# A change to a kernel

A Trainium2 kernel in raw Bass. Each change is traced through the code before it is run; then its result is given, and at the end why.

## The inputs

From the reference program:

~~~python
kernel_name = 'mk_decoder_postln_d2_seqx_r8_98fb0b'
~~~

The reference program's inputs, by name, type and shape:

~~~text
x: float32 [8, 128, 512]
ctx_4096: float32 [8, 128, 512]
mask_1x1xSxS2_ff0: float32 [1, 1, 128, 128]
L0_attn_w_down: float32 [128, 512]
L0_attn_b_down: float32 [128]
L0_attn_w_up: float32 [512, 128]
L0_attn_b_up: float32 [512]
L0_attn_gate1: float32 []
L0_attn_hy_in_w: float32 [552, 128]
L0_attn_hy_conv_w: float32 [288, 1, 7]
L0_attn_hy_conv_b: float32 [288]
L0_attn_hy_dt_bias: float32 [4]
L0_attn_hy_A_log: float32 [4]
L0_attn_hy_D: float32 [4]
L0_attn_hy_fcD_w: float32 [4, 256]
L0_attn_hy_norm_w: float32 [256]
L0_attn_hy_out_w: float32 [128, 256]
L0_xattn_Wq: float32 [1536, 512]
L0_xattn_Wk: float32 [384, 512]
L0_xattn_Wv: float32 [384, 512]
L0_xattn_Wo: float32 [512, 1536]
L0_ffn_gate_w: int32 [512, 1792]
L0_ffn_gate_z: int32 [4, 1792]
L0_ffn_gate_s: float32 [4, 1792]
L0_ffn_up_w: int32 [512, 1792]
L0_ffn_up_z: int32 [4, 1792]
L0_ffn_up_s: float32 [4, 1792]
L0_ffn_down_w: int32 [1792, 512]
L0_ffn_down_z: int32 [14, 512]
L0_ffn_down_s: float32 [14, 512]
L1_attn_w_qkv: float32 [1536, 512]
L1_attn_b_qkv: float32 [1536]
L1_attn_w_out: float32 [512, 512]
L1_attn_b_out: float32 [512]
L1_xattn_Wq: float32 [4096, 512]
L1_xattn_Wk: float32 [1024, 512]
L1_xattn_Wv: float32 [1024, 512]
L1_xattn_Wo: float32 [512, 4096]
L1_xattn_q_norm_w: float32 [128]
L1_xattn_k_norm_w: float32 [128]
L1_ffn_W: float32 [512, 512]
L1_ffn_b: float32 [512]
L1_ffn_A: float32 [8, 16, 512]
L1_ffn_B: float32 [8, 512, 16]
L1_ffn_router_W: float32 [8, 512]
L1_ffn_router_b: float32 [8]
~~~

## The kernel

This version passes the check below. Parts that the changes do not touch are left out, as marked.

~~~python
import math
from contextlib import ExitStack
import numpy as np
import concourse.bass as bass
from concourse import mybir
from concourse.alu_op_type import AluOpType as ALU
FP32 = mybir.dt.float32
F32R = mybir.dt.float32r
INT32 = mybir.dt.int32
ACT = mybir.ActivationFunctionType
AX = mybir.AxisListType.X
P = 128
B, S, D = 8, 128, 512
KC = D // P
TOK = B * S
HALF = 512
# ... lines 17 to 19 left out
def raw(ap):
    return ap.bitcast(FP32)
class Memory:
    def __init__(self, sb):
        self.xtok = sb("xtok", [P, B, D])
        self.xT_hi = sb("xT_hi", [P, KC, TOK], F32R)
        self.xT_lo = sb("xT_lo", [P, KC, TOK], F32R)
        self.cT_hi = sb("cT_hi", [P, KC, TOK], F32R)
        self.cT_lo = sb("cT_lo", [P, KC, TOK], F32R)
        self.ident, self.ones = sb("ident", [P, P]), sb("ones", [P, P])
# ... lines 30 to 32 left out
        self.norm_bank = None
class Chain:
# ... lines 35 to 40 left out
    def end(self):
        assert self.n == self.per, (self.n, self.per)
def three(pe, out, a_hi, a_lo, b_hi, b_lo, first, last):
    pe.matmul(out, a_hi, b_hi, start=first, stop=False)
    pe.matmul(out, a_lo, b_hi, start=False, stop=False)
    return pe.matmul(out, a_hi, b_lo, start=False, stop=last)
# ... lines 47 to 49 left out
def norm_vector(dve, m, s, transposed=True):
    for b in range(B):
        dve.bn_stats(m.stats[:, b, :], m.xtok[:, b, :]).then_inc(s["stats"], 1)
    dve.wait_ge(s["stats"], B)
    for b in range(B):
        dve.bn_aggr(m.meanvar[:, b, :], m.stats[:, b, :]).then_inc(s["aggr"], 1)
    dve.wait_ge(s["aggr"], B)
    dve.tensor_scalar(m.var[:, :], m.meanvar[:, :, 1], LN_EPS, None, ALU.add).then_inc(s["var"], 1)
    dve.wait_ge(s["rstd"], 1)
    for b in range(B + 2):
        if b < B:
            dve.tensor_scalar(m.xtok[:, b, :], m.xtok[:, b, :], m.meanvar[:, b, 0:1], m.rstd[:, b:b + 1],
                              ALU.subtract, ALU.mult).then_inc(s["x"], 1)
        if transposed and b >= 2:
            t = b - 2
            dve.wait_ge(s["hi"], t + 1)
            dve.tensor_tensor(m.xT_lo[:, :, t * P:(t + 1) * P], m.norm_bank[t % 2][:, :].rearrange("p (c n) -> p c n", c=KC),
                              raw(m.xT_hi[:, :, t * P:(t + 1) * P]), ALU.subtract).then_inc(s["lo"], 1)
def norm_gpsimd(pool, m, s):
    pool.wait_ge(s["var"], 1)
    pool.tensor_tensor(m.rstd[:, :], m.var[:, :], m.minus_half[:, 0:B], ALU.pow).then_inc(s["rstd"], 1)
def norm_tensor(pe, m, s):
    for b in range(B):
        pe.wait_ge(s["x"], b + 1)
        if b >= 2:
            pe.wait_ge(s["lo"], b - 1)
        for c in range(KC):
            last = pe.transpose(m.norm_bank[b % 2][:, c * P:(c + 1) * P], m.xtok[:, b, c * P:(c + 1) * P], m.ident[:, :])
        last.then_inc(s["turned"], 1)
def norm_scalar(act, m, s):
    for b in range(B):
        act.wait_ge(s["turned"], b + 1)
        act.activation(m.xT_hi[:, :, b * P:(b + 1) * P], m.norm_bank[b % 2][:, :].rearrange("p (c n) -> p c n", c=KC),
                       ACT.Copy).then_inc(s["hi"], 1)
# ... lines 84 to 91 left out
def hydra_stage(nc, m, io, sem):
    with ExitStack() as ctx:
        def sb(name, shape, dt=FP32):
            return ctx.enter_context(nc.sbuf_tensor("hy_" + name, shape, dt))
        def pb(name, n=HALF):
            return ctx.enter_context(nc.psum_tensor("hy_" + name, [P, n], FP32))
# ... lines 98 to 113 left out
        gate = sb("gate", [P, 1])
# ... lines 115 to 122 left out
        sp = [sb(f"sp{i}", [P, L * 2 * NH]) for i in range(6)]
# ... lines 124 to 137 left out
        bank = [pb(f"bank{i}") for i in range(6)]
# ... lines 139 to 145 left out
        with nc.Block() as block:
            @block.sync
            def _(sp_):
# ... lines 149 to 167 left out
            def _(pool):
# ... lines 169 to 197 left out
            def _(pe):
# ... lines 199 to 264 left out
            def _(act):
# ... lines 266 to 275 left out
                with act.Fori(0, LAYERS) as i:
# ... lines 277 to 295 left out
                    for t in range(L):
                        act.wait_ge(s["y_tr"], L * i + t + 1)
                        for c in range(2):
                            act.activation(yT[:, c, t * P:(t + 1) * P], bank[2 + t % 2][:, c * P:(c + 1) * P], ACT.Copy,
                                           scale=norm_w[:, c:c + 1]).then_inc(s["y_T"], 1)
# ... lines 301 to 304 left out
            def _(dve):
# ... lines 306 to 309 left out
                pre = Chain(dve, s["alpha"])
# ... lines 311 to 317 left out
                with dve.Fori(0, LAYERS) as i:
# ... lines 319 to 371 left out
                    for t in range(L + 1):
# ... lines 373 to 379 left out
                        if t:
                            dve.wait_ge(s["y_mm"], L * i + t)
                            dve.tensor_tensor(yz[:, t - 1, :], bank[(t - 1) % 2][:, 0:DIN], z_act[:, t - 1, :], ALU.mult).then_inc(s["yz"], 1)
# ... lines 383 to 387 left out
                dve.wait_ge(ld["up"], 48)
                dve.scalar_tensor_tensor(m.xtok[:, :, :], m.xtok[:, :, :], 2.0, bc(b_up[:, :], 1, [P, B, D]), ALU.mult, ALU.add).then_inc(s["xres"], 1)
                for h in range(2):
                    cols = slice(h * HALF, (h + 1) * HALF)
                    dve.wait_ge(s["u"], 2 * LAYERS + h + 1)
                    pre.step(dve.tensor_scalar(x_mid[:, cols], x_mid[:, cols], mix[:, 0:1], None, ALU.mult))
                    dve.scalar_tensor_tensor(hm[:, cols], uT[:, cols], mix[:, 1:2], x_mid[:, cols], ALU.mult, ALU.add).then_inc(s["mixed"], 1)
                dve.wait_ge(s["xres"], 1)
                for b in range(B):
                    dve.wait_ge(s["up_mm"], b + 1)
                    dve.tensor_tensor(m.xtok[:, b, :], m.xtok[:, b, :], bank[b % 2][:, :], ALU.add).then_inc(s["resid"], 1)
def cross0_stage(nc, m, io, sem):
    G, HD, Q = 4, 96, 4
    ROW, BLOCKS = 32, 3
    FEATS = G * HD
    KEYS = 2 * P
    UNITS = Q * B
    CTX_ITEMS = B + 2 * BLOCKS
    FILLS = UNITS
    PIECES_Q, PIECES_O = KC, BLOCKS
    STEPS = UNITS + 4
    with ExitStack() as ctx:
        def sb(name, shape, dt=FP32):
            return ctx.enter_context(nc.sbuf_tensor("xa0_" + name, shape, dt))
        def pb(name, n=HALF):
            return ctx.enter_context(nc.psum_tensor("xa0_" + name, [P, n], FP32))
        SLOT = KC * FEATS
        raw_k, raw_v = (m.pre[:, n * SLOT:(n + 1) * SLOT].rearrange("p (c n) -> p c n", c=KC) for n in range(2))
        raw_q = raw_k
        raw_o = m.pre[:, SLOT:2 * SLOT].rearrange("p (j n) -> p j n", j=BLOCKS)
        wide_hi, wide_lo = (sb(n, [P, 2, SLOT], F32R) for n in ("wide_hi", "wide_lo"))
        k_hi, k_lo, v_hi, v_lo = (w[:, n, :].rearrange("p (c n) -> p c n", c=KC) for n in range(2) for w in (wide_hi, wide_lo))
        q0_hi, q0_lo = (sb(n, [P, SLOT], F32R) for n in ("q_hi", "q_lo"))
        spare_hi, spare_lo = (x[:, 0:3, :].rearrange("p c n -> p (c n)") for x in (m.cT_hi, m.cT_lo))
        out_hi, out_lo = (x[:, 2 * TOK:2 * TOK + 2 * BLOCKS * P].rearrange("p (a n) -> p a n", a=2) for x in (spare_hi, spare_lo))
        kT = sb("kT", [P, BLOCKS, B, KEYS])
        v = sb("v", [P, B, 2, FEATS])
        qT = sb("qT", [P, 2, BLOCKS, 2 * P])
        prob = sb("prob", [P, 3, Q, KEYS])
        prT = sb("prT", [P, 2 * Q, P])
        peak, total, inv = (sb(n, [P, 3, Q]) for n in ("peak", "total", "inv"))
        score = pb("score", 4 * HALF)
        score4 = score[:, :].rearrange("p (r n) -> p r n", r=4)
        turn = pb("turn", 2 * HALF)
# ... lines 432 to 438 stand in the diff
        def wq(i):
            hi, lo = (q0_hi, q0_lo) if i % 2 == 0 else (spare_hi, spare_lo)
            return [w[:, 0:SLOT].rearrange("p (c n) -> p c n", c=KC) for w in (hi, lo)]
        def wo(i):
            return [w[:, 1 - i % 2, :].rearrange("p (j n) -> p j n", j=BLOCKS) for w in (wide_hi, wide_lo)]
        def mixed(w, c):
            return w[:, c, :].rearrange("p (g j f) -> p j g f", g=G, j=BLOCKS)
        def blocks(w, c):
            return w[:, c, :].rearrange("p (j g f) -> p j g f", g=G, j=BLOCKS)
# ... lines 448 to 451 left out
        with nc.Block() as block_:
            @block_.sync
            def _(sp):
                src = io["wq0"].rearrange("(c p) (g i n) -> p c g i n", p=P, g=G, i=Q)
                out = io["wo0"].rearrange("(g i j f) n -> f g i j n", g=G, i=Q, j=BLOCKS)
                for i in range(Q):
                    if i == 0:
                        sp.wait_ge(s["k_lo"], KC)
                    else:
                        sp.wait_ge(s["split_q"], PIECES_Q * i)
                    for g in range(G):
                        sp.dma_start(raw_q[:, :, g * HD:(g + 1) * HD], src[:, :, g, i, :]).then_inc(s["ld_q"], 16)
                    if i == 0:
                        sp.wait_ge(s["v_lo"], 1)
                    else:
# ... lines 467 to 472 stand in the diff
                    one = m.ones[:, 0:1].unsqueeze(2).unsqueeze(2).to_broadcast(list(src.shape)) if len(src.shape) == 4 else \
                        bc(m.ones[:, 0:1], 2, [P, 1, src.shape[2]])
                    pool.tensor_tensor(hi, src, one, ALU.mult).then_inc(s["hi"], 1)
                    pool.wait_ge(s["hi"], n)
                    pool.tensor_tensor(lo, src, raw(hi), ALU.subtract).then_inc(done, 1)
                def split_q(i, c):
                    if c == 0:
                        pool.wait_ge(s["ld_q"], 16 * G * (i + 1))
                        if i == 1:
                            pool.wait_ge(s["pre_mm"], CTX_ITEMS)
                        if i >= 2:
                            pool.wait_ge(s["q_mm"], B * (i - 1))
                    hi, lo = wq(i)
                    split(mixed(raw_q, c), blocks(hi, c), blocks(lo, c), s["split_q"], (PIECES_Q + PIECES_O) * i + c + 1)
                def split_o(i, j):
                    if j == 0:
                        pool.wait_ge(s["ld_o"], 16 * G * (i + 1))
                        if i < 2:
                            pool.wait_ge(s["pre_mm"], CTX_ITEMS + (B if i == 0 else B + 2 * BLOCKS))
                        else:
                            pool.wait_ge(s["rows"], B * (i - 1))
                    hi, lo = wo(i)
                    split(raw_o[:, j:j + 1, :], hi[:, j:j + 1, :], lo[:, j:j + 1, :], s["split_o"],
                          (PIECES_Q + PIECES_O) * i + PIECES_Q + j + 1)
                norm_gpsimd(pool, m, n0)
                for c in range(PIECES_Q):
                    split_q(0, c)
                for j in range(PIECES_O):
                    split_o(0, j)
                for t in range(STEPS):
                    u = t - 3
                    if UNITS - B <= u < UNITS:
                        batch_rstd(pool, m, n1, u % B)
                    if t < UNITS:
                        pool.wait_ge(s["inv"], t + 1)
                        pool.tensor_tensor(prob[:, t % 3, :, :], prob[:, t % 3, :, :], bc(inv[:, t % 3, :], 2, [P, Q, KEYS]),
# ... lines 509 to 516 left out
            def _(pe):
                def keys(out, x_hi, x_lo, j, h):
                    cols = slice(h * HALF, (h + 1) * HALF)
# ... lines 520 to 522 left out
                def values_of(out, x_hi, x_lo, b):
                    cols = slice(b * P, (b + 1) * P)
# ... lines 525 to 527 left out
                def queries(f, out):
                    p = f // 2
                    i, cols = p // 4, slice(p % 4 * 2 * P, (p % 4 + 1) * 2 * P)
                    if f % (2 * 4) == 0:
                        pe.wait_ge(s["split_q"], PIECES_Q * (i + 1))
                    hi, lo = wq(i)
# ... lines 534 to 565 left out
                def scores(u):
# ... lines 567 to 573 left out
                    for j in range(BLOCKS):
                        for r in range(G):
                            part = slice(r * ROW, (r + 1) * ROW)
# ... lines 577 to 602 left out
                def out_rows(u):
                    i = u // B
                    pe.wait_ge(s["out_lo"], u + 1)
                    pe.wait_ge(s["q"], min(u + 6, FILLS))
                    if u % B == 0:
                        pe.wait_ge(s["split_o"], PIECES_O * (i + 1))
                    if u:
                        pe.wait_ge(s["add"], u)
                    hi, lo = wo(i)
                    for j in range(BLOCKS):
                        cols = slice(j * P, (j + 1) * P)
                        last = three(pe, rows[:, :], out_hi[:, u % 2, cols], out_lo[:, u % 2, cols], hi[:, j, :], lo[:, j, :],
                                     j == 0, j == BLOCKS - 1)
                    last.then_inc(s["rows"], 1)
# ... lines 617 to 641 left out
            def _(act):
# ... lines 643 to 707 left out
            def _(dve):
                dve.wait_ge(s["v_hi"], 1)
                dve.tensor_tensor(v_lo, raw_v, raw(v_hi), ALU.subtract).then_inc(s["v_lo"], 1)
                for c in range(KC):
                    dve.wait_ge(s["k_hi"], c + 1)
                    dve.tensor_tensor(blocks(k_lo, c), mixed(raw_k, c), raw(blocks(k_hi, c)), ALU.subtract).then_inc(s["k_lo"], 1)
# ... lines 714 to 730 left out
                        dve.tensor_tensor(m.xtok[:, b, :], m.xtok[:, b, :], rows[:, :], ALU.add).then_inc(s["add"], 1)
# ... lines 732 to 748 left out
def cross1_stage(nc, m, io, sem):
    G, HD, Q = 8, 128, 4
    UNITS = G * B
    QW, KW = Q * HD, 2 * HD
    PIECES_Q, PIECES_KV, PIECES_O = 4, 2, 4
    STEPS = UNITS + 4
    with ExitStack() as ctx:
        def sb(name, shape, dt=FP32):
            return ctx.enter_context(nc.sbuf_tensor("xa1_" + name, shape, dt))
        def pb(name):
            return ctx.enter_context(nc.psum_tensor("xa1_" + name, [P, HALF], FP32))
# ... lines 760 to 767 left out
        v_hi, v_lo = (sb(n, [P, 3, HD], F32R) for n in ("v_hi", "v_lo"))
        prob = sb("prob", [P, 2, Q, S])
        pr_hi, pr_lo = (sb(n, [P, Q, S], F32R) for n in ("pr_hi", "pr_lo"))
        peak, total, inv = (sb(n, [P, 2, Q]) for n in ("peak", "total", "inv"))
        out_hi, out_lo = (sb(n, [P, 2, Q, S], F32R) for n in ("out_hi", "out_lo"))
        qp, kvp, qt, kt, score, turn, mixed, rows = (pb(n) for n in ("qp", "kvp", "qt", "kt", "score", "turn", "mixed", "rows"))
# ... lines 774 to 778 left out
        with nc.Block() as block:
            @block.sync
            def _(sp):
# ... lines 782 to 803 left out
            def _(pool):
                def split(src, hi, lo, done, n):
                    one = bc(m.ones[:, 0:1], 2, [P, src.shape[1], src.shape[2]])
                    pool.tensor_tensor(hi, src, one, ALU.mult).then_inc(s["hi"], 1)
# ... lines 808 to 816 left out
                def split_q(g, i):
# ... lines 818 to 823 left out
                def split_o(g, i):
# ... lines 825 to 856 left out
            def _(pe):
                def project_kv(u):
                    g, b = u // B, u % B
                    cols = slice(b * P, (b + 1) * P)
# ... lines 861 to 871 left out
                def project_q(u):
                    g, b = u // B, u % B
                    cols = slice(b * P, (b + 1) * P)
# ... lines 875 to 916 left out
                def out_rows(u):
                    g = u // B
                    pe.wait_ge(s["out_lo"], u + 1)
                    if u % B == 0:
                        pe.wait_ge(s["split_o"], PIECES_O * (g + 1))
                    if u:
                        pe.wait_ge(s["add"], u)
                    for h in range(Q):
                        last = three(pe, rows[:, :], out_hi[:, u % 2, h, :], out_lo[:, u % 2, h, :],
                                     o_hi[:, g % 2, h, :], o_lo[:, g % 2, h, :], h == 0, h == Q - 1)
                    last.then_inc(s["rows"], 1)
# ... lines 928 to 963 left out
            def _(act):
# ... lines 965 to 1015 left out
            def _(dve):
# ... lines 1017 to 1026 left out
                for t in range(STEPS):
                    u = t - 2
                    if 0 <= u < UNITS:
# ... lines 1030 to 1032 left out
                        dve.reciprocal(inv[:, u % 2, :], total[:, u % 2, :]).then_inc(s["inv"], 1)
                    u = t - 4
                    if 0 <= u:
# ... lines 1036 to 1039 left out
                        dve.tensor_tensor(m.xtok[:, b, :], m.xtok[:, b, :], rows[:, :], ALU.add).then_inc(s["add"], 1)
# ... lines 1041 to 1044 left out
                    if t < UNITS:
# ... lines 1046 to 1048 left out
                        dve.tensor_tensor(v_lo[:, t % 3, :], kvp[:, HD:KW], raw(v_hi[:, t % 3, :]), ALU.subtract).then_inc(s["v_lo"], 1)
                    u = t - 2
                    if 0 <= u < UNITS:
# ... lines 1052 to 1054 left out
                        dve.tensor_tensor(pr_lo[:, :, :].rearrange("p h n -> p (h n)"), turn[:, :],
                                          raw(pr_hi[:, :, :]).rearrange("p h n -> p (h n)"), ALU.subtract).then_inc(s["pr_lo"], 1)
                    if t < UNITS:
# ... lines 1058 to 1060 left out
                        dve.tensor_reduce(ssq[:, 0:Q], qn[:, :, :], AX, ALU.add).then_inc(s["ssq"], 1)
# ... lines 1062 to 1067 left out
                    if 0 <= u < UNITS:
                        dve.wait_ge(s["score"], u + 1)
                        if u >= 2:
                            dve.wait_ge(s["turn"], u - 1)
                        dve.tensor_tensor(prob[:, u % 2, :, :], score[:, :].rearrange("p (h n) -> p h n", h=Q),
                                          bc(mask[:, :], 1, [P, Q, S]), ALU.add).then_inc(s["masked"], 1)
# ... lines 1074 to 1078 left out
                    if u >= UNITS - B:
                        batch_low(dve, m, n4, u % B, kt[:, :])
                    if t < UNITS:
# ... lines 1082 to 1085 left out
                        dve.tensor_tensor(qn[:, :, :], qp[:, :].rearrange("p (h n) -> p h n", h=Q), bc(rs[:, 0:Q], 2, [P, Q, HD]),
                                          ALU.mult).then_inc(s["qn"], 1)
                        dve.tensor_scalar(kn[:, :], kvp[:, 0:HD], rs[:, Q:Q + 1], None, ALU.mult).then_inc(s["kn"], 1)
                    u = t - 2
                    if 0 <= u < UNITS:
                        dve.wait_ge(s["out_hi"], u + 1)
                        if u >= 2:
                            dve.wait_ge(s["rows"], u - 1)
                        dve.tensor_tensor(out_lo[:, u % 2, :, :].rearrange("p h n -> p (h n)"), mixed[:, :],
                                          raw(out_hi[:, u % 2, :, :]).rearrange("p h n -> p (h n)"), ALU.subtract).then_inc(s["out_lo"], 1)
INNER = 1792
# ... lines 1097 to 1256 stand in the diff
AC = AH // HC
def batch_stats(dve, m, s, b):
    dve.bn_stats(m.stats[:, b, :], m.xtok[:, b, :]).then_inc(s["stats"], 1)
    dve.wait_ge(s["stats"], b + 1)
    dve.bn_aggr(m.meanvar[:, b, :], m.stats[:, b, :]).then_inc(s["aggr"], 1)
    dve.wait_ge(s["aggr"], b + 1)
    dve.tensor_scalar(m.var[:, b:b + 1], m.meanvar[:, b, 1:2], LN_EPS, None, ALU.add).then_inc(s["var"], 1)
def batch_rstd(pool, m, s, b):
    pool.wait_ge(s["var"], b + 1)
    pool.tensor_tensor(m.rstd[:, b:b + 1], m.var[:, b:b + 1], m.minus_half[:, 0:1], ALU.pow).then_inc(s["rstd"], 1)
def batch_scale(dve, m, s, b):
    dve.wait_ge(s["rstd"], b + 1)
    dve.tensor_scalar(m.xtok[:, b, :], m.xtok[:, b, :], m.meanvar[:, b, 0:1], m.rstd[:, b:b + 1],
                      ALU.subtract, ALU.mult).then_inc(s["x"], 1)
def batch_turn(pe, m, s, b, bank):
    pe.wait_ge(s["x"], b + 1)
    for c in range(KC):
        last = pe.transpose(bank[:, c * P:(c + 1) * P], m.xtok[:, b, c * P:(c + 1) * P], m.ident[:, :])
    last.then_inc(s["turned"], 1)
def batch_high(act, m, s, b, bank):
    act.wait_ge(s["turned"], b + 1)
    act.activation(m.xT_hi[:, :, b * P:(b + 1) * P], bank.rearrange("p (c n) -> p c n", c=KC), ACT.Copy).then_inc(s["hi"], 1)
def batch_low(dve, m, s, b, bank):
    dve.wait_ge(s["hi"], b + 1)
    dve.tensor_tensor(m.xT_lo[:, :, b * P:(b + 1) * P], bank.rearrange("p (c n) -> p c n", c=KC),
                      raw(m.xT_hi[:, :, b * P:(b + 1) * P]), ALU.subtract).then_inc(s["lo"], 1)
def self_stage(nc, m, io, sem):
    UNITS = B * AC
    PAIR = 2 * P
    ROW = 32
# ... lines 1287 to 1289 left out
    with ExitStack() as ctx:
        def sb(name, shape, dt=FP32):
            return ctx.enter_context(nc.sbuf_tensor("sa_" + name, shape, dt))
        def pb(name, n=HALF):
            return ctx.enter_context(nc.psum_tensor("sa_" + name, [P, n], FP32))
# ... lines 1295 to 1313 left out
        peak, total, inv = (sb(n, [P, 3, HC]) for n in ("peak", "total", "inv"))
        score = pb("score", 4 * HALF)
        score4 = score[:, :].rearrange("p (j n) -> p j n", j=4)
        turn = pb("turn", HC * S)
# ... lines 1318 to 1323 left out
        def pair_qk(pe, p, c, q_out, k_out):
            cols = slice(p * PAIR, (p + 1) * PAIR)
# ... lines 1326 to 1348 left out
        with nc.Block() as block:
            @block.sync
            def _(sp):
                cols = io["w_qkvT"].rearrange("(c p) n -> p c n", p=P)
# ... lines 1353 to 1364 left out
            def _(pool):
# ... lines 1366 to 1369 left out
                pool.tensor_tensor(w_lo[:, :, D:2 * D], raw_k, raw(w_hi[:, :, D:2 * D]), ALU.subtract).then_inc(s["k_lo"], 1)
# ... lines 1371 to 1387 left out
            def _(pe):
# ... lines 1389 to 1422 left out
                def out_rows(b):
                    pe.wait_ge(s["oT_lo"], AC * (b + 1))
                    pe.wait_ge(s["o_lo"], 1)
                    for c in range(AC):
                        last = three(pe, proj[:, :], oT_hi[:, b % 2, c, :], oT_lo[:, b % 2, c, :], wo_hi[:, c, :], wo_lo[:, c, :],
                                     c == 0, c == AC - 1)
                    last.then_inc(s["rows"], 1)
# ... lines 1430 to 1474 left out
            def _(act):
# ... lines 1476 to 1541 left out
            def _(dve):
# ... lines 1543 to 1551 left out
                dve.tensor_copy(wv_hi[:, :, :], raw_v).then_inc(s["v_hi"], 1)
                dve.wait_ge(s["v_hi"], 1)
                dve.tensor_tensor(wv_lo[:, :, :], raw_v, raw(wv_hi[:, :, :]), ALU.subtract).then_inc(s["v_lo"], 1)
# ... lines 1555 to 1563 left out
                        dve.tensor_tensor(m.xtok[:, b, :], m.xtok[:, b, :], proj[:, :], ALU.add).then_inc(s["add"], 1)
# ... lines 1565 to 1597 left out
def lora_stage(nc, m, io, sem):
    with ExitStack() as ctx:
        def sb(name, shape, dt=FP32):
            return ctx.enter_context(nc.sbuf_tensor("lo_" + name, shape, dt))
        def pb(name):
            return ctx.enter_context(nc.psum_tensor("lo_" + name, [P, HALF], FP32))
# ... lines 1604 to 1615 left out
        low = [pb(f"low{i}") for i in range(2)]
        rows = [pb(f"rows{i}") for i in range(2)]
# ... lines 1618 to 1622 left out
        with nc.Block() as block:
            @block.sync
            def _(sp):
# ... lines 1626 to 1636 left out
            def _(pool):
                pool.wait_ge(s["ld_w"], 48)
                pool.wait_ge(s["hi"], 2)
                pool.tensor_tensor(w_lo[:, :, :], w_raw[:, :, :], raw(w_hi[:, :, :]), ALU.subtract).then_inc(s["lo"], 1)
                pool.tensor_tensor(b_lo[:, :], b_raw[:, :], raw(b_hi[:, :]), ALU.subtract).then_inc(s["lo"], 1)
                norm_gpsimd(pool, m, n5)
            @block.tensor
            def _(pe):
# ... lines 1645 to 1649 left out
                pe.wait_ge(s["lo"], 1)
                for n in range(2):
# ... lines 1652 to 1654 left out
                    last.then_inc(s["low"], 1)
                pe.wait_ge(s["wide"], 1)
                pe.matmul(small[:, 64:64 + B], wide[:, :, :].rearrange("b e r -> b (e r)"), m.ident[0:B, 0:B], start=True, stop=True).then_inc(s["route"], 1)
                pe.wait_ge(s["lo"], 2)
                for b in range(B):
# ... lines 1660 to 1665 left out
                    three(pe, rows[b % 2][:, :], t_hi[:, b, :], t_lo[:, b, :], b_hi[:, :], b_lo[:, :], False, True).then_inc(s["rows"], 1)
            @block.scalar
            def _(act):
# ... lines 1669 to 1671 left out
            def _(dve):
                ch = Chain(dve, s["chain"])
                for src, dst in ((m.xT_hi, q_hi), (m.xT_lo, q_lo)):
                    ch.step(dve.tensor_reduce(dst[:, :, :].rearrange("p c b -> p (c b)"),
                                              raw(src[:, :, :]).rearrange("p c (b s) -> p (c b) s", s=S)[:, :, Q_FIRST:Q_END], AX, ALU.add))
# ... lines 1677 to 1679 left out
                dve.tensor_copy(w_hi[:, :, :], w_raw[:, :, :]).then_inc(s["hi"], 1)
                dve.tensor_copy(b_hi[:, :], b_raw[:, :]).then_inc(s["hi"], 1)
# ... lines 1682 to 1691 left out
                dve.wait_ge(s["low"], 2)
                for n in range(2):
                    bs = slice(4 * n, 4 * n + 4)
                    ch.step(dve.tensor_tensor(t[:, bs, :], low[n][:, :].rearrange("p (b s) -> p b s", b=4), bc(route[:, bs], 2, [P, 4, S]), ALU.mult))
                dve.tensor_copy(t_hi[:, :, :], t[:, :, :]).then_inc(s["t_hi"], 1)
                dve.wait_ge(s["t_hi"], 1)
                dve.tensor_tensor(t_lo[:, :, :], t[:, :, :], raw(t_hi[:, :, :]), ALU.subtract).then_inc(s["t_lo"], 1)
                dve.tensor_tensor(m.xtok[:, :, :], m.xtok[:, :, :], bc(bias[:, :], 1, [P, B, D]), ALU.add).then_inc(s["res"], 1)
                dve.wait_ge(s["res"], 1)
                for b in range(B):
                    dve.wait_ge(s["rows"], b + 1)
                    dve.tensor_tensor(m.xtok[:, b, :], m.xtok[:, b, :], rows[b % 2][:, :], ALU.add).then_inc(s["add"], 1)
# ... lines 1704 to 1710 stand in the diff
            return ctx.enter_context(nc.sbuf_tensor(name, shape, dt))
# ... lines 1712 to 1717 stand in the diff
                early.close()
            def sem(name):
                used.append(nc.alloc_semaphore(name))
                return used[-1]
            stage(nc, m, io, sem)
            if n < len(STAGES) - 1:
                nc.clear_and_free_semaphores(used)
                nc.all_engine_barrier()
def own_features():
# ... lines 1727 to 1732 left out
def kernel(**inputs):
# ... lines 1734 to 1738 left out
    host = {
        "x": a["x"], "xT": T(a["x"].reshape(TOK, D)),
# ... lines 1741 to 1745 left out
        "ctxT": T(a["ctx_4096"].reshape(TOK, D)), "mask": a["mask_1x1xSxS2_ff0"],
        **{w.lower() + n: T(a[f"L{n}_xattn_{w}"]) for n in "01" for w in ("Wq", "Wk", "Wv", "Wo")},
        **{f"{w}_{x}": a[f"L0_ffn_{w}_{x}"] for w in ("gate", "up", "down") for x in "wzs"},
        "w_qkvT": T(a["L1_attn_w_qkv"]), "b_qkv": a["L1_attn_b_qkv"], "w_oT": T(a["L1_attn_w_out"]), "b_out": a["L1_attn_b_out"],
        "own": own_features(), "alibi": alibi_bias(),
        "f_wT": T(a["L1_ffn_W"]), "f_b": a["L1_ffn_b"], "f_aT": T(a["L1_ffn_A"].reshape(E_ * R_, D)),
        "f_bT": np.ascontiguousarray(a["L1_ffn_B"].transpose(0, 2, 1)).reshape(E_ * R_, D),
# ... lines 1753 to 1756 left out
    arrays, io = {}, {}
# ... lines 1758 to 1760 left out
        io[name] = tensor
    io["out"] = nc.dram_tensor("out", (B, S, D), FP32, kind="ExternalOutput").ap()
# ... lines 1763 to 1765 left out
~~~

## The check

Each version is built for the chip and then run in the instruction-level simulator with its race detector on. The run must end, and the outputs must be finite and agree with the reference within bounds. A version can fail by a data race, a semaphore race, a deadlock, NaN or inf, wrong values, a read of memory that it has not written, or a refusal by the build. The simulator fills memory that was never written with NaN and refuses most reads of bytes that still belong to an earlier tile. The race detector takes semaphore waits and drains, with what follows from them, as order. Queue order serves between TensorE's matmuls and transposes, except in the row-tile case below; on another engine it does not order a compute instruction's write after an earlier compute instruction's read, whatever the distance. It also counts as data races, when nothing orders them, two engines on one PSUM bank and 32-partition quadrant, reads included; two matmuls from different row tiles of one tiling mode into one bank and quadrant; and two Pool instructions in which different Q7 cores both read or both write the same 16 partitions, the cores being counted from each operand's start partition. A wait on an engine's compute instruction covers its earlier compute instructions. Most reads of SBUF or PSUM bytes last written under another tensor's name are refused, padding included.

## Change 1, to the kernel above

~~~diff
--- before.py
+++ after.py
@@ -432,7 +432,7 @@
         pv, rows = pb("pv"), pb("rows")
         m.norm_bank = [pv, rows]
         s = {n: sem("xa0_" + n) for n in (
-            "k_hi", "k_lo", "v_hi", "v_lo", "ld_q", "ld_o", "hi", "split_q", "split_o", "pre_mm", "pre_ev", "q_mm", "q",
+            "k_hi", "k_lo", "v_hi", "v_lo", "ld_q", "ld_o", "ld_next", "hi", "split_q", "split_o", "pre_mm", "pre_ev", "q_mm", "q",
             "score", "peak", "exp", "inv", "norm", "turn", "prT", "pv", "out_hi", "out_lo", "rows", "add")}
         n0 = norm_sems(sem, "n0")
         n1 = norm_sems(sem, "n1")
@@ -467,6 +467,11 @@
                         sp.wait_ge(s["split_o"], PIECES_O * i)
                     for g in range(G):
                         sp.dma_start(raw_o[g * ROW:(g + 1) * ROW, :, :], out[:, g, i, :, :]).then_inc(s["ld_o"], 16)
+                ffn_scales(sp, io, m.scales, s["ld_next"])
+                sp.wait_ge(s["split_q"], PIECES_Q * Q)
+                sp.wait_ge(s["split_o"], PIECES_O * Q)
+                ffn_stage_inputs(sp, io, *ffn_stage_buffer(m.pre), 0, s["ld_next"])
+                sp.wait_ge(s["ld_next"], 96)
             @block_.gpsimd
             def _(pool):
                 def split(src, hi, lo, done, n):
@@ -1097,160 +1102,244 @@
 MT = 2
 TURNS = INNER // (MT * P)
 WIDE = MT * P
+TILES = INNER // P
+def ffn_stage_inputs(sp, io, dest_q, dest_z, g, done):
+    cols = slice(g * WIDE, (g + 1) * WIDE)
+    for n, w in enumerate(("gate", "up")):
+        sp.dma_start(dest_q[:, :, n, :], io[w + "_w"].rearrange("(c p) n -> p c n", p=P)[:, :, cols]).then_inc(done, 16)
+        sp.dma_start(dest_z[:, :, n, :], io[w + "_z"][:, cols].partition_broadcast(P)).then_inc(done, 16)
+def ffn_stage_buffer(flat):
+    return [flat[:, n * KC * 2 * WIDE:(n + 1) * KC * 2 * WIDE].bitcast(INT32).rearrange("p (c a n) -> p c a n", c=KC, a=2) for n in range(2)]
+def ffn_scales(sp, io, dest, done):
+    for n, w in enumerate(("gate", "up")):
+        sp.dma_start(dest[n * KC * TILES:(n + 1) * KC * TILES, :], io[w + "_s"].rearrange("g (t n) -> (g t) n", n=P)).then_inc(done, 16)
 def ffn0_stage(nc, m, io, sem):
+    UNITS = 4 * TURNS
+    RING = 6
+    LAST = TURNS - 1
     with ExitStack() as ctx:
         def sb(name, shape, dt=FP32):
             return ctx.enter_context(nc.sbuf_tensor("ff_" + name, shape, dt))
         def pb(name):
             return ctx.enter_context(nc.psum_tensor("ff_" + name, [P, HALF], FP32))
-        gu_q, gu_z = (sb(n, [P, KC, 2, WIDE], INT32) for n in ("gu_q", "gu_z"))
-        gu_s, gu_w = (sb(n, [P, KC, 2, WIDE]) for n in ("gu_s", "gu_w"))
-        gu_hi, gu_lo = (sb(n, [P, KC, 2, WIDE], F32R) for n in ("gu_hi", "gu_lo"))
+        other = sb("other", [P, 2 * KC * 2 * WIDE])
+        stage = [ffn_stage_buffer(m.pre), ffn_stage_buffer(other)]
+        w = sb("w", [P, 2, KC, 2, WIDE], F32R)
+        sT = sb("sT", [P, 2, KC, TILES])
+        acc = sb("acc", [P, 2, 4, HALF])
         dn_q, dn_z = (sb(n, [P, MT, D], INT32) for n in ("dn_q", "dn_z"))
         dn_s, dn_w = (sb(n, [P, MT, D]) for n in ("dn_s", "dn_w"))
-        dn_hi, dn_lo = (sb(n, [P, MT, D], F32R) for n in ("dn_hi", "dn_lo"))
-        act_g = sb("act_g", [P, 2, HALF])
-        h = sb("h", [P, 2, HALF])
-        h_hi, h_lo = (sb(n, [P, MT, TOK], F32R) for n in ("h_hi", "h_lo"))
-        gate = [pb(f"gate{i}") for i in range(2)]
-        up = [pb(f"up{i}") for i in range(2)]
+        dn_hi, dn_lo = (sb(n, [P, 2, MT, D], F32R) for n in ("dn_hi", "dn_lo"))
+        h_hi, h_lo = (x[:, :, :].rearrange("p (a k) n -> p a k n", a=2) for x in (m.cT_hi, m.cT_lo))
+        ring = [pb(f"ring{i}") for i in range(RING)]
         rows = [pb(f"rows{i}") for i in range(2)]
-        m.norm_bank = gate
         s = {n: sem("ff_" + n) for n in (
-            "ld_gu", "ld_dn", "sub_gu", "sub_dn", "w_gu", "w_dn", "hi_gu", "hi_dn", "lo_gu", "lo_dn", "gate",
-            "up", "silu", "h", "h_hi", "h_lo", "rows", "add")}
+            "ld_gu", "ld_dn", "w_first", "w", "sT_mm", "sT", "grp", "ca", "cd", "sum", "silu", "h", "h_hi", "h_lo",
+            "dn_sub", "dn_w", "dn_hi", "dn_lo", "rows", "add")}
         n2 = norm_sems(sem, "n2")
-        CHAINS = 2 * MT
+        mid, end, drain = {}, {}, []
+        for n in range(4, 4 * LAST):
+            g, j = n // 4, n % 4
+            mid[n], end[n] = [(g - 1, 2 * j)], [(g - 1, 2 * j + 1)]
+        n = 4 * LAST
+        for j in range(2):
+            mid[n + j] = [(LAST - 1, 4 * j), (LAST - 1, 4 * j + 1)]
+            end[n + j] = [(LAST - 1, 4 * j + 2), (LAST - 1, 4 * j + 3)]
+        end[n + 2], mid[n + 3], end[n + 3] = [(LAST, 0)], [(LAST, 1)], [(LAST, 2)]
+        drain = [(LAST, b) for b in range(3, B)]
+        def column(n, i):
+            t = MT * (n // 4) + n % MT
+            return sT[:, i // 4, i % 4, t:t + 1]
         with nc.Block() as block:
             @block.sync
             def _(sp):
-                def load(g):
-                    sp.wait_ge(s["sub_gu"], g)
-                    sp.wait_ge(s["w_gu"], g)
-                    cols = bass.ds(g * WIDE, WIDE)
-                    for n, w in enumerate(("gate", "up")):
-                        q, z, sc = (io[f"{w}_{x}"] for x in "wzs")
-                        sp.dma_start(gu_q[:, :, n, :], q.rearrange("(c p) n -> p c n", p=P)[:, :, cols]).then_inc(s["ld_gu"], 16)
-                        sp.dma_start(gu_z[:, :, n, :], z[:, cols].partition_broadcast(P)).then_inc(s["ld_gu"], 16)
-                        sp.dma_start(gu_s[:, :, n, :], sc[:, cols].partition_broadcast(P)).then_inc(s["ld_gu"], 16)
-                    sp.wait_ge(s["sub_dn"], g)
-                    sp.wait_ge(s["w_dn"], g)
-                    rows_ = bass.ds(g * MT, MT)
-                    sp.dma_start(dn_q[:, :, :], io["down_w"].rearrange("(m p) n -> p m n", p=P)[:, rows_, :]).then_inc(s["ld_dn"], 16)
-                    sp.dma_start(dn_z[:, :, :], io["down_z"][rows_, :].partition_broadcast(P)).then_inc(s["ld_dn"], 16)
-                    sp.dma_start(dn_s[:, :, :], io["down_s"][rows_, :].partition_broadcast(P)).then_inc(s["ld_dn"], 16)
-                load(0)
-                with sp.Fori(1, TURNS) as g:
-                    load(g)
+                for g in range(TURNS):
+                    if g:
+                        if g >= 3:
+                            sp.wait_ge(s["w"], KC * (g - 2))
+                        elif g == 2:
+                            sp.wait_ge(s["w_first"], KC)
+                        ffn_stage_inputs(sp, io, *stage[g % 2], g, s["ld_gu"])
+                        sp.wait_ge(s["dn_sub"], g)
+                        sp.wait_ge(s["dn_w"], MT * g)
+                    part = slice(g * MT, (g + 1) * MT)
+                    sp.dma_start(dn_q[:, :, :], io["down_w"].rearrange("(m p) n -> p m n", p=P)[:, part, :]).then_inc(s["ld_dn"], 16)
+                    sp.dma_start(dn_z[:, :, :], io["down_z"][part, :].partition_broadcast(P)).then_inc(s["ld_dn"], 16)
+                    sp.dma_start(dn_s[:, :, :], io["down_s"][part, :].partition_broadcast(P)).then_inc(s["ld_dn"], 16)
             @block.gpsimd
             def _(pool):
-                def scale(g):
-                    pool.wait_ge(s["sub_gu"], g + 1)
-                    pool.tensor_tensor(gu_w[:, :, :, :], gu_w[:, :, :, :], gu_s[:, :, :, :], ALU.mult).then_inc(s["w_gu"], 1)
-                    pool.wait_ge(s["sub_dn"], g + 1)
-                    pool.tensor_tensor(dn_w[:, :, :], dn_w[:, :, :], dn_s[:, :, :], ALU.mult).then_inc(s["w_dn"], 1)
-                def low(g):
-                    pool.wait_ge(s["hi_gu"], g + 1)
-                    pool.tensor_tensor(gu_lo[:, :, :, :], gu_w[:, :, :, :], raw(gu_hi[:, :, :, :]), ALU.subtract).then_inc(s["lo_gu"], 1)
-                    pool.wait_ge(s["hi_dn"], g + 1)
-                    pool.tensor_tensor(dn_lo[:, :, :], dn_w[:, :, :], raw(dn_hi[:, :, :]), ALU.subtract).then_inc(s["lo_dn"], 1)
-                scale(0)
-                low(0)
-                with pool.Fori(1, TURNS) as g:
-                    scale(g)
-                    low(g)
-                norm_gpsimd(pool, m, n2)
+                def low(n):
+                    g, half, k = n // 4, n % 4 // 2, n % MT
+                    cols = slice(half * HALF, (half + 1) * HALF)
+                    pool.wait_ge(s["h_hi"], n + 1)
+                    pool.tensor_tensor(h_lo[:, g % 2, k, cols], acc[:, n % 2, 2, :], raw(h_hi[:, g % 2, k, cols]),
+                                       ALU.subtract).then_inc(s["h_lo"], 1)
+                def total(n, a):
+                    pool.wait_ge(s["cd"], 4 * n + 2 + 2 * a)
+                    pool.tensor_tensor(acc[:, n % 2, 2 * a, :], acc[:, n % 2, 2 * a, :], acc[:, n % 2, 2 * a + 1, :], ALU.add).then_inc(s["sum"], 1)
+                def product(n):
+                    pool.wait_ge(s["silu"], n + 1)
+                    pool.wait_ge(s["sum"], 2 * n + 2)
+                    pool.tensor_tensor(acc[:, n % 2, 2, :], acc[:, n % 2, 0, :], acc[:, n % 2, 2, :], ALU.mult).then_inc(s["h"], 1)
+                for n in range(UNITS):
+                    g, j = n // 4, n % 4
+                    if n:
+                        low(n - 1)
+                    total(n, 0)
+                    if j == 0:
+                        pool.wait_ge(s["dn_sub"], g + 1)
+                        for k in range(MT):
+                            pool.tensor_tensor(dn_w[:, k, :], dn_w[:, k, :], dn_s[:, k, :], ALU.mult).then_inc(s["dn_w"], 1)
+                    total(n, 1)
+                    product(n)
+                low(UNITS - 1)
+                for b in range(B):
+                    batch_rstd(pool, m, n2, b)
             @block.tensor
             def _(pe):
-                def group(g):
-                    pe.wait_ge(s["lo_gu"], g + 1)
-                    for j in range(CHAINS):
-                        half, k = j // MT, j % MT
-                        cols = slice(half * HALF, (half + 1) * HALF)
-                        pe.wait_ge(s["h"], CHAINS * g + max(j - 1, 0))
-                        for n, (bank, done) in enumerate(((gate[j % 2], s["gate"]), (up[j % 2], s["up"]))):
-                            for c in range(KC):
-                                last = three(pe, bank[:, :], gu_hi[:, c, n, k * P:(k + 1) * P], gu_lo[:, c, n, k * P:(k + 1) * P],
-                                             m.xT_hi[:, c, cols], m.xT_lo[:, c, cols], c == 0, c == KC - 1)
-                            last.then_inc(done, 1)
-                    pe.wait_ge(s["lo_dn"], g + 1)
-                    for b in range(B):
-                        pe.wait_ge(s["h_lo"], CHAINS * g + MT * (b // 4 + 1))
-                        pe.wait_ge(s["add"], B * g + max(b - 1, 0))
-                        for k in range(MT):
-                            last = three(pe, rows[b % 2][:, :], h_hi[:, k, b * P:(b + 1) * P], h_lo[:, k, b * P:(b + 1) * P],
-                                         dn_hi[:, k, :], dn_lo[:, k, :], k == 0, k == MT - 1)
-                        last.then_inc(s["rows"], 1)
-                group(0)
-                with pe.Fori(1, TURNS) as g:
-                    group(g)
-                norm_tensor(pe, m, n2)
+                def group(n, i):
+                    q = 8 * n + i
+                    g, half, k, c, a = n // 4, n % 4 // 2, n % MT, i % 4, i // 4
+                    cols = slice(half * HALF, (half + 1) * HALF)
+                    if q >= RING:
+                        pe.wait_ge(s["cd"] if i % 2 else s["ca"], (q - RING) // 2 + 1)
+                    elif q == RING - 1:
+                        pe.wait_ge(s["sT"], 1)
+                    f = slice(k * P, (k + 1) * P)
+                    bank = ring[q % RING]
+                    pe.matmul(bank[:, :], w[:, g % 2, c, a, f], m.xT_hi[:, c, cols], start=True, stop=False)
+                    pe.matmul(bank[:, :], w[:, g % 2, c, a, f], m.xT_lo[:, c, cols], start=False, stop=True).then_inc(s["grp"], 1)
+                def out_rows(g, b):
+                    r = B * g + b
+                    half = b // 4
+                    pe.wait_ge(s["dn_lo"], MT * (g + 1))
+                    pe.wait_ge(s["h_lo"], 4 * g + 2 * (half + 1))
+                    if r >= 2:
+                        pe.wait_ge(s["add"], r - 1)
+                    for k in range(MT):
+                        last = three(pe, rows[r % 2][:, :], h_hi[:, g % 2, k, b * P:(b + 1) * P], h_lo[:, g % 2, k, b * P:(b + 1) * P],
+                                     dn_hi[:, g % 2, k, :], dn_lo[:, g % 2, k, :], k == 0, k == MT - 1)
+                    last.then_inc(s["rows"], 1)
+                def turn(b):
+                    if b == 0:
+                        pe.wait_ge(s["cd"], 4 * UNITS)
+                        pe.wait_ge(s["ca"], 4 * UNITS)
+                    if b >= 2:
+                        pe.wait_ge(n2["lo"], b - 1)
+                    batch_turn(pe, m, n2, b, ring[b % 2][:, :])
+                pe.transpose(ring[RING - 1][:, 0:2 * KC * TILES], m.scales[0:2 * KC * TILES, :],
+                             m.ident[0:2 * KC * TILES, 0:2 * KC * TILES]).then_inc(s["sT_mm"], 1)
+                for n in range(UNITS):
+                    g, j = n // 4, n % 4
+                    if n == 0:
+                        pe.wait_ge(s["w_first"], KC)
+                    elif j == 0:
+                        pe.wait_ge(s["w"], KC * g)
+                    for i in range(4):
+                        group(n, i)
+                    for r in mid.get(n, ()):
+                        out_rows(*r)
+                    for i in range(4, 8):
+                        group(n, i)
+                    for r in end.get(n, ()):
+                        out_rows(*r)
+                for n, r in enumerate(drain):
+                    out_rows(*r)
+                    if n:
+                        turn(n - 1)
+                for b in range(len(drain) - 1, B):
+                    turn(b)
             @block.scalar
             def _(act):
-                def group(g):
-                    for j in range(CHAINS + 1):
-                        if j < CHAINS:
-                            act.wait_ge(s["gate"], CHAINS * g + j + 1)
-                            act.activation(act_g[:, j % 2, :], gate[j % 2][:, :], ACT.Silu).then_inc(s["silu"], 1)
-                        if j:
-                            n = j - 1
-                            half, k = n // MT, n % MT
-                            act.wait_ge(s["h"], CHAINS * g + n + 1)
-                            act.wait_ge(s["rows"], B * g)
-                            act.activation(h_hi[:, k, half * HALF:(half + 1) * HALF], h[:, n % 2, :], ACT.Copy).then_inc(s["h_hi"], 1)
-                group(0)
-                with act.Fori(1, TURNS) as g:
-                    group(g)
-                norm_scalar(act, m, n2)
+                def part(n, i):
+                    act.wait_ge(s["grp"], 8 * n + i + 1)
+                    act.activation(acc[:, n % 2, i // 2, :], ring[(8 * n + i) % RING][:, :], ACT.Copy, scale=column(n, i)).then_inc(s["ca"], 1)
+                def high(n):
+                    g, half, k = n // 4, n % 4 // 2, n % MT
+                    act.wait_ge(s["h"], n + 1)
+                    if g >= 2:
+                        act.wait_ge(s["rows"], B * (g - 1))
+                    act.activation(h_hi[:, g % 2, k, half * HALF:(half + 1) * HALF], acc[:, n % 2, 2, :], ACT.Copy).then_inc(s["h_hi"], 1)
+                act.wait_ge(s["sT_mm"], 1)
+                act.activation(sT[:, :, :, :].rearrange("p a c t -> p (a c t)"), ring[RING - 1][:, 0:2 * KC * TILES], ACT.Copy).then_inc(s["sT"], 1)
+                act.wait_ge(s["sT"], 1)
+                for n in range(UNITS):
+                    g, j = n // 4, n % 4
+                    if n >= 2:
+                        act.wait_ge(s["h_lo"], n - 1)
+                    part(n, 0)
+                    part(n, 2)
+                    if n:
+                        high(n - 1)
+                    if j == 1:
+                        for k in range(MT):
+                            act.wait_ge(s["dn_w"], MT * g + k + 1)
+                            if g >= 2 and k == 0:
+                                act.wait_ge(s["rows"], B * (g - 1))
+                            act.activation(dn_hi[:, g % 2, k, :], dn_w[:, k, :], ACT.Copy).then_inc(s["dn_hi"], 1)
+                    act.wait_ge(s["sum"], 2 * n + 1)
+                    act.activation(acc[:, n % 2, 0, :], acc[:, n % 2, 0, :], ACT.Silu).then_inc(s["silu"], 1)
+                    part(n, 4)
+                    part(n, 6)
+                high(UNITS - 1)
+                for b in range(B):
+                    batch_high(act, m, n2, b, ring[b % 2][:, :])
             @block.vector
             def _(dve):
-                def subtract(g):
-                    dve.wait_ge(s["ld_gu"], 96 * (g + 1))
-                    dve.wait_ge(s["lo_gu"], g)
-                    dve.tensor_tensor(gu_w[:, :, :, :], gu_q[:, :, :, :], gu_z[:, :, :, :], ALU.subtract).then_inc(s["sub_gu"], 1)
-                    dve.wait_ge(s["ld_dn"], 48 * (g + 1))
-                    dve.wait_ge(s["lo_dn"], g)
-                    dve.tensor_tensor(dn_w[:, :, :], dn_q[:, :, :], dn_z[:, :, :], ALU.subtract).then_inc(s["sub_dn"], 1)
-                def high_gu(g):
-                    dve.wait_ge(s["w_gu"], g + 1)
-                    dve.wait_ge(s["up"], CHAINS * g)
-                    dve.tensor_copy(gu_hi[:, :, :, :], gu_w[:, :, :, :]).then_inc(s["hi_gu"], 1)
-                def high_dn(g):
-                    dve.wait_ge(s["w_dn"], g + 1)
-                    dve.wait_ge(s["rows"], B * g)
-                    dve.tensor_copy(dn_hi[:, :, :], dn_w[:, :, :]).then_inc(s["hi_dn"], 1)
-                def group(g, last):
-                    for j in range(CHAINS + 1):
-                        if j < CHAINS:
-                            dve.wait_ge(s["silu"], CHAINS * g + j + 1)
-                            dve.wait_ge(s["up"], CHAINS * g + j + 1)
-                            dve.wait_ge(s["h_lo"], CHAINS * g + max(j - 1, 0))
-                            dve.tensor_tensor(h[:, j % 2, :], act_g[:, j % 2, :], up[j % 2][:, :], ALU.mult).then_inc(s["h"], 1)
-                        if j:
-                            n = j - 1
-                            half, k = n // MT, n % MT
-                            dve.wait_ge(s["h_hi"], CHAINS * g + n + 1)
-                            dve.tensor_tensor(h_lo[:, k, half * HALF:(half + 1) * HALF], h[:, n % 2, :],
-                                              raw(h_hi[:, k, half * HALF:(half + 1) * HALF]), ALU.subtract).then_inc(s["h_lo"], 1)
-                        if j == 1 and not last:
-                            subtract(g + 1)
-                    if not last:
-                        high_gu(g + 1)
-                    for b in range(B):
-                        dve.wait_ge(s["rows"], B * g + b + 1)
-                        dve.wait_ge(s["add"], B * g + b)
-                        dve.tensor_tensor(m.xtok[:, b, :], m.xtok[:, b, :], rows[b % 2][:, :], ALU.add).then_inc(s["add"], 1)
-                    if not last:
-                        high_dn(g + 1)
-                subtract(0)
-                high_gu(0)
-                high_dn(0)
-                group(0, False)
-                with dve.Fori(1, TURNS - 1) as g:
-                    group(g, False)
-                group(TURNS - 1, True)
-                dve.wait_ge(s["add"], B * TURNS)
-                norm_vector(dve, m, n2)
+                def part(n, i):
+                    dve.wait_ge(s["grp"], 8 * n + i + 1)
+                    dve.wait_ge(s["ca"], 4 * n + i // 2 + 1)
+                    dve.scalar_tensor_tensor(acc[:, n % 2, i // 2, :], ring[(8 * n + i) % RING][:, :], column(n, i), acc[:, n % 2, i // 2, :],
+                                             ALU.mult, ALU.add).then_inc(s["cd"], 1)
+                def add_rows(g, b):
+                    r = B * g + b
+                    dve.wait_ge(s["rows"], r + 1)
+                    if g:
+                        dve.wait_ge(s["add"], r - B + 1)
+                    dve.tensor_tensor(m.xtok[:, b, :], m.xtok[:, b, :], rows[r % 2][:, :], ALU.add).then_inc(s["add"], 1)
+                q, z = stage[0]
+                for c in range(KC):
+                    dve.tensor_tensor(w[:, 0, c, :, :], q[:, c, :, :], z[:, c, :, :], ALU.subtract).then_inc(s["w_first"], 1)
+                dve.wait_ge(s["sT"], 1)
+                for n in range(UNITS):
+                    g, j = n // 4, n % 4
+                    for r in end.get(n - 1, ()):
+                        add_rows(*r)
+                    if j == 0:
+                        dve.wait_ge(s["ld_dn"], 48 * (g + 1))
+                        if g:
+                            dve.wait_ge(s["dn_lo"], MT * g)
+                        dve.tensor_tensor(dn_w[:, :, :], dn_q[:, :, :], dn_z[:, :, :], ALU.subtract).then_inc(s["dn_sub"], 1)
+                    part(n, 1)
+                    part(n, 3)
+                    if g < LAST:
+                        q, z = stage[(g + 1) % 2]
+                        if j == 0:
+                            dve.wait_ge(s["ld_gu"], 64 * (g + 1))
+                            dve.wait_ge(s["grp"], 32 * g)
+                        dve.tensor_tensor(w[:, (g + 1) % 2, j, :, :], q[:, j, :, :], z[:, j, :, :], ALU.subtract).then_inc(s["w"], 1)
+                    for r in mid.get(n, ()):
+                        add_rows(*r)
+                    part(n, 5)
+                    part(n, 7)
+                    if j == 1:
+                        for k in range(MT):
+                            dve.wait_ge(s["dn_hi"], MT * g + k + 1)
+                            dve.tensor_tensor(dn_lo[:, g % 2, k, :], dn_w[:, k, :], raw(dn_hi[:, g % 2, k, :]), ALU.subtract).then_inc(s["dn_lo"], 1)
+                for r in end[UNITS - 1]:
+                    add_rows(*r)
+                for b in range(B):
+                    if b >= 3:
+                        add_rows(LAST, b)
+                    if b >= 5:
+                        batch_low(dve, m, n2, b - 5, ring[(b - 5) % 2][:, :])
+                    dve.wait_ge(s["add"], B * LAST + b + 1)
+                    batch_stats(dve, m, n2, b)
+                    if b:
+                        batch_scale(dve, m, n2, b - 1)
+                batch_scale(dve, m, n2, B - 1)
+                for b in range(3, B):
+                    batch_low(dve, m, n2, b, ring[b % 2][:, :])
 AH = 32
 AD = D // AH
 HC = P // AD
@@ -1704,7 +1793,7 @@
                 dve.wait_ge(s["add"], B)
                 norm_vector(dve, m, n5, transposed=False)
 STAGES = (hydra_stage, cross0_stage, ffn0_stage, self_stage, cross1_stage, lora_stage)
-PREFETCHED = 2
+PREFETCHED = 3
 def program(nc, io):
     with ExitStack() as ctx:
         def sb(name, shape, dt=FP32):
@@ -1712,6 +1801,7 @@
         m = Memory(sb)
         early = ctx.enter_context(ExitStack())
         m.pre = early.enter_context(nc.sbuf_tensor("pre", [P, KC * TOK], FP32))
+        m.scales = early.enter_context(nc.sbuf_tensor("scales", [P, P], FP32))
         for n, stage in enumerate(STAGES):
             used = []
             if n == PREFETCHED:
~~~

### Trace

1. Hunks in order.
- cross0 gains the semaphore `ld_next`.
- cross0's sync queue gains `ffn_scales` into `m.scales`, waits on `split_q` and `split_o`, the group-0 loads into `m.pre`, and a wait for 96.
- ffn0 is rewritten: stage buffers `m.pre`/`other`, `w` as [P,2,4,2,256], `sT`, `acc`, a six-bank `ring`, two `rows` banks, h views in `m.cT_hi`/`m.cT_lo`, new semaphores, and a batched norm.
- `PREFETCHED` goes from 2 to 3.
- `m.scales` [128,128] is allocated in `early`.

2. Do the prefetch loads overwrite data still in use? `ffn_stage_buffer` makes two pieces of 4·2·256 = 2048 words, exactly the 4096 of `m.pre`. cross0 reads its `raw_q`/`raw_o` slots there in Pool `split`. The last increments are `split_q` 16 and `split_o` 12, and SP waits for `PIECES_Q * Q` = 16 and `PIECES_O * Q` = 12. The earlier `raw_k`/`raw_v` reads sit behind `k_lo` and `v_lo`. Two scale DMAs and four input DMAs give 96, and only the full 96 is waited on. That holds.

3. Space. ffn0 needs about 80.5 KiB over roughly 98 KiB held, far below the limit. For cross0: Memory 5·16384 + 1024 plus a few hundred bytes, `pre` 16384, `scales` 512, and own buffers 24576+12288+24576+24576+6144+12288+4096+144 = 108688. The sum is near 208900 of about 212,800 bytes, assuming lines 30 to 32 hold only the small norm tiles. Hydra's total is not printed. PSUM in ffn0 is 6 + 2 = 8 banks.

4. Scales. KC·TILES = 4·14 = 56, so rows 0 to 111 are written and the transpose reads `m.scales[0:112, :]` with a 112×112 identity into `ring[5]`. The index order (a, c, t) matches `sT`, and t = 2g+k matches the weight columns. q = 5, the first group on that bank, waits for `sT` 1. ACT waits for `sT` before using it as scale, and DVE does too.

5. Ring reuse. q = 8n+i reuses the bank of q−6, of the same parity. For q = 6 the wait is `ca` 1 (part(0,0)); for q = 7 it is `cd` 1. For q = 100 it is `ca` 48, and q' = 94 is even item 47, so its count is 48. ACT reads even banks and DVE odd ones, each behind `grp`. No bank conflict appears.

6. `acc` slots. part(n,0) on ACT waits for `h_lo` n−1, which is Pool's low(n−2). That low waited for `h_hi`, and Pool earlier waited for `cd` and `silu`. So the ACT, DVE and Pool reads of unit n−2 are all ordered. total(n,0) waits for `cd` 4n+2, silu for `sum` 2n+1, product for `silu` n+1 and `sum` 2n+2. Closed by these counts.

7. Down weights. `dn_w` is rewritten after `dn_lo` 2g, which follows ACT's `dn_hi`. `dn_hi[g%2]` waits for `rows` 8(g−1), the last row of group g−2, and `dn_lo` follows `dn_hi`. The `dn_q`/`dn_z`/`dn_s` reload waits for `dn_sub` g and `dn_w` 2g. DVE's `dn_sub` g comes after `ld_dn` 48g, so only one `ld_dn` load is in flight.

8. Output rows. LAST = 6. At n = 4 the pair is (0,0), (0,1). At n = 24 it is (5,0), (5,1), then (5,2), (5,3). At 26 and 27 come (6,0) to (6,2), and the drain takes (6,3) to (6,7). out_rows(5,1), r = 41, needs `add` 40, which is (4,7), added by DVE at the start of n = 24. r = 48 needs `add` 47, row (5,6), added at the start of n = 26. There is no cycle.

9. Tail. PE turn(2) needs `lo` 1, given by DVE at b = 5 after add_rows(6,5), whose out_rows precede turn(1). turn(3) needs `lo` 2 at b = 6, and add_rows(6,6) was issued before turn(2). b = 7 needs out_rows(6,7), which follows turn(2). turn(4) needs `lo` 3, also at b = 7. The tail ends without a deadlock.

10. Does each wait on `ld_gu` name one load? The loads are `ffn_stage_inputs(sp, io, *stage[g % 2], g, s["ld_gu"])`, four DMAs or 64 per g, from g = 1. DVE waits `dve.wait_ge(s["ld_gu"], 64 * (g + 1))`, so at n = 0 it waits for 64 before reading `stage[1]`.
- SP's path: at g = 1 it issues load 1 into `other`, waits for `dn_sub` 1 and `dn_w` 2, and issues the down load. At g = 2 it waits for `w_first` 4 and issues load 2 into `m.pre` on the same `ld_gu`.
- Does any of those waits imply that load 1 landed? `w_first` reads `stage[0]`, loaded in cross0. `dn_sub` 1 follows `ld_dn` 48. `dn_w` 2 follows total(0,0), hence `cd` 2 from part(0,1) and part(0,3). All of these precede DVE's wait for `ld_gu` 64 in its program. None depends on load 1.

11. So loads 1 and 2, eight DMAs, may be in flight on one counter. The Trainium skill's DMA page says a shared semaphore's count can be filled by a later DMA's early engine completions, and asks for one semaphore per in-flight slot. It also says that nothing orders DMAs across the 16 engines and that issue on one queue does not order completion. Thus 64 can be met by, say, 50 from load 1 and 14 from load 2, and DVE would subtract from unlanded bytes of `other`.

12. A middle trip repeats it. At g = 3 SP waits for `w` 4, meaning load 1 was consumed. That frees `stage[1]` but says nothing of load 2, whose wait is for 128. Load 3 then increments beside load 2. At g = 6 the wait is `w` 16, load 4 consumed, with load 5 possibly still flying. The waits for 64 to 320 are all ambiguous; only 384, the final total, is not. The removed `load(g)` waited for `sub_gu` g first, so it kept one load in flight.

13. Weighing. Arithmetic, banks, slots and deadlock close. The fault is the double-buffered load on the single semaphore `ld_gu`: a wait that increments of two different loads can meet. The unordered read of `other` is its consequence, so a data race is the next most likely label. The forecast is a semaphore race, met first at DVE's wait for 64.

Verdict before the run: it fails with a semaphore race (chance of passing: 15 in 100).

### Result

The version failed with a semaphore race.

~~~text
SemaphoreRace: SP (I-5282) increments semaphore 100:ff_ld_gu from 64 to 80 and is not ordered after DVE (I-7301)'s wait for it >= 64, which can be met by SP (I-5272) (incremented it to 16), SP (I-5273) (incremented it to 32), SP (I-5274) (incremented it to 48), SP (I-5275) (incremented it to 64) and also by SP (I-5273) (incremented it to 32), SP (I-5274) (incremented it to 48), SP (I-5275) (incremented it to 64) and this update: on hardware the wait may pass after either.
~~~

## Trying a fix

Steps 10 to 12 found this: I-5272 to I-5275 are load 1's DMAs on `ff_ld_gu`, I-5282 belongs to load 2, and I-7301 is DVE's wait for 64. A repair can give each buffer of `stage` its own semaphore, keeping both loads in flight.

~~~diff
--- before.py
+++ after.py
@@ -1135,5 +1135,5 @@
         rows = [pb(f"rows{i}") for i in range(2)]
         s = {n: sem("ff_" + n) for n in (
-            "ld_gu", "ld_dn", "w_first", "w", "sT_mm", "sT", "grp", "ca", "cd", "sum", "silu", "h", "h_hi", "h_lo",
+            "ld_gu0", "ld_gu1", "ld_dn", "w_first", "w", "sT_mm", "sT", "grp", "ca", "cd", "sum", "silu", "h", "h_hi", "h_lo",
             "dn_sub", "dn_w", "dn_hi", "dn_lo", "rows", "add")}
         n2 = norm_sems(sem, "n2")
@@ -1160,5 +1160,5 @@
                         elif g == 2:
                             sp.wait_ge(s["w_first"], KC)
-                        ffn_stage_inputs(sp, io, *stage[g % 2], g, s["ld_gu"])
+                        ffn_stage_inputs(sp, io, *stage[g % 2], g, s[f"ld_gu{g % 2}"])
                         sp.wait_ge(s["dn_sub"], g)
                         sp.wait_ge(s["dn_w"], MT * g)
@@ -1316,5 +1316,5 @@
                         q, z = stage[(g + 1) % 2]
                         if j == 0:
-                            dve.wait_ge(s["ld_gu"], 64 * (g + 1))
+                            dve.wait_ge(s[f"ld_gu{(g + 1) % 2}"], 64 * ((g + 2) // 2))
                             dve.wait_ge(s["grp"], 32 * g)
                         dve.tensor_tensor(w[:, (g + 1) % 2, j, :, :], q[:, j, :, :], z[:, j, :, :], ALU.subtract).then_inc(s["w"], 1)
~~~

Loads 1, 3, 5 count 64, 128, 192 on `ld_gu1`, and loads 2, 4, 6 the same on `ld_gu0`; DVE's formula gives these. Load g follows `w` 4(g−2), hence DVE's wait for load g−2 on that semaphore. `ld_dn` keeps one load in flight, and `ld_next` is awaited only at its total. One semaphore more is a small cost. A second fault behind the first, in values or the tail, is the main risk. Chance of passing: 87 in 100.

The patched version passed the check.

The patched version passed in the simulator and was not run on a chip. The patch cures the fault: `ld_gu1` and `ld_gu0` each have one load in flight at a time, and loads 1 and 2 may still overlap. It gives up no overlap and adds no wait. The forecast's link through `w` 4(g−2) applies from g = 3; loads 1 and 2 are the first on their semaphores. No value fault or tail fault showed.

## Why change 1 failed

The rule behind the message: an increment that a wait did not count races when it is ordered neither after the wait nor after the increments that the wait counted, and the wait can also be met with it in place of one of those. Load 2's increments were ordered after neither. The removed `load(g)` was protected by `sp.wait_ge(s["sub_gu"], g)`, since that subtraction followed the wait for the previous load.

A chip could read stale data: the Trainium skill's DMA page reports partitions still stale under such sharing on trn2. The failing version was not run on a chip.

The trace in hindsight. The forecast was right. Step 10 decided it: it asked whether SP's waits before load 2 imply that load 1 landed, and found none that does. Step 11 drew the shared-count consequence.

Step 9 misnames a call: what precedes turn(2) in PE's program is `out_rows(6,6)`, while `add_rows(6,6)` is DVE's, at b = 6. Its conclusion, no deadlock, agrees with the run of the patched version.

Step 3 rested on left-out lines: it assumed small norm tiles in Memory, and hydra's total was unprinted. The build completed, so that space doubt is settled.

The unordered read of `other`, named as a consequence, is not in the patched version: DVE's first wait on `ld_gu1` is for 64, which only load 1 can meet, since load 3 follows `w` 4.

To carry over. When a change double-buffers DMA loads, check that the waits before issuing the next load prove that the previous load on the same semaphore has completed; otherwise add such a wait or, to keep both loads in flight, give each in-flight buffer its own semaphore.
